# A change to a kernel

A Trainium2 kernel in raw Bass. Each change is traced through the code before it is run; then its result is given, and at the end why.

## The inputs

From the reference program:

~~~python
kernel_name = 'mk_decoder_postln_d1_seqx_r4_81aeb2'
~~~

The reference program's inputs, by name, type and shape:

~~~text
x: float32 [8, 112, 256]
ctx_1024: float32 [8, 375, 256]
mask_1x1xSxS2_ik0: int32 [1, 1, 112, 375]
L0_attn_w_qkv: float32 [256, 3072]
L0_attn_w_out: float32 [1024, 256]
L0_attn_b_out: float32 [256]
L0_xattn_Wq: float32 [256, 256]
L0_xattn_bq: float32 [256]
L0_xattn_Wk: float32 [256, 256]
L0_xattn_bk: float32 [256]
L0_xattn_Wv: float32 [256, 256]
L0_xattn_bv: float32 [256]
L0_xattn_Wo: float32 [256, 256]
L0_xattn_bo: float32 [256]
L0_ffn_up: float32 [8, 512, 256]
L0_ffn_gate: float32 [8, 512, 256]
L0_ffn_down: float32 [8, 256, 512]
L0_ffn_router: float32 [8, 256]
L0_ffn_w_up_s: float32 [512, 256]
L0_ffn_w_gate_s: float32 [512, 256]
L0_ffn_w_down_s: float32 [256, 512]
~~~

## The kernel

This version passes the check below. Parts that the changes do not touch are left out, as marked.

~~~python
from contextlib import ExitStack
import concourse.bass as bass
from concourse import mybir
dt = mybir.dt
F32, F32R, BF16, I32, U32 = dt.float32, dt.float32r, dt.bfloat16, dt.int32, dt.uint32
ALU = mybir.AluOpType
ACT = mybir.ActivationFunctionType
AX = mybir.AxisListType
B, S, C = 8, 112, 256
KC = C // 128
H = 16
D1 = 64
INNER = H * D1
G1 = 4
S2 = 375
KT = 3
SK = S2 // KT
D2 = C // H
VP = 32
E, HID = 8, 512
HT = HID // 128
T = B * S
TILE = 128
ROUTED_TILES = (T - E) // TILE + E
EPS = 1e-5
MASKED = 1e30
S2P = S2 + 1
PAIRS_H = H // 2
PARTS_K, PARTS_Q = (0, 1, 0, 1), (0, 0, 1, 1)
STACK_DMAS = len(PARTS_K) * 2
LAG = 3
PT_RING = 8
FEWEST_PAIRS = (T + 2 * TILE - 1) // (2 * TILE)
EXTRA_PAIRS = ROUTED_TILES // 2 - FEWEST_PAIRS
PAIRS = B // 2
def build(nc, a, out):
    ctx = ExitStack()
    with ctx:
        def sb(name, shape, d=F32):
            return ctx.enter_context(nc.sbuf_tensor(name, shape, d))
        def sem(name):
            return ctx.enter_context(nc.semaphore(name))
        def sems(name, n):
            return [sem(f"{name}_{j}") for j in range(n)]
        bank = [ctx.enter_context(nc.psum_tensor(f"bank{j}", [128, 512], F32)) for j in range(8)]
        slots_x = nc.dram_tensor("slots_x", (ROUTED_TILES * TILE, C), F32, kind="Internal").ap()
        slots_y = nc.dram_tensor("slots_y", (ROUTED_TILES * TILE, C), F32, kind="Internal").ap()
        k_parts = nc.dram_tensor("k_parts", (2, 2, C, S2P), F32, kind="Internal").ap()
        q_parts = nc.dram_tensor("q_parts", (2, 2, C, S), F32, kind="Internal").ap()
        ident = sb("ident", [128, 128])
# ... lines 51 to 65 left out
        UG, DN = KC * 2 * HID, HT * C
        ARENA = E * (UG + DN)
        with ExitStack() as upper:
            upper.enter_context(nc.sbuf_tensor("lower_half", [128, ARENA // 2], F32))
            kst = upper.enter_context(nc.sbuf_tensor("kst", [128, 2, PAIRS_H, S2P], F32R))
            qst = upper.enter_context(nc.sbuf_tensor("qst", [128, 2, PAIRS_H, S], F32R))
            p2_more = upper.enter_context(nc.sbuf_tensor("p2_more", [S, 4, S2], F32))
            pT2 = upper.enter_context(nc.sbuf_tensor("pT2", [128, PT_RING, KT, S], F32))
        arena = sb("arena", [128, ARENA])
        top = [0]
        def carve(n):
            top[0] += n
            assert top[0] <= ARENA // 2 or top[0] - n >= ARENA // 2 and top[0] <= ARENA
            return arena[:, top[0] - n:top[0]]
# ... lines 80 to 97 left out
        mid = sb("mid", [128, 1, 2 * KC * S2])
# ... lines 99 to 107 left out
        p2_all = sb("p2", [128, 4 * S2])
# ... lines 109 to 135 left out
        ends = sb("ends", [128, E + 1])
# ... lines 137 to 139 left out
        steps7 = sb("steps7", [128, 7])
        eidx = sb("eidx", [128, E])
        tiles_i = sb("tiles_i", [1, ROUTED_TILES])
        past = sb("past", [1, ROUTED_TILES, E - 1])
        expertf = sb("expertf", [1, ROUTED_TILES])
        expert = sb("expert", [1, ROUTED_TILES], I32)
        taken = sb("taken", [1, EXTRA_PAIRS])
        extraf = sb("extraf", [1, 1])
        extra_i = sb("extra_i", [1, 1], I32)
        xs = sb("xs", [128, 2, C])
        xsT = sb("xsT", [128, 2, KC, 128])
        lgT = mid[0:E, 0, 0:T]
        hr = mid[:, 0, 0:2 * HID].rearrange("p (b n) -> p b n", b=2)
        hrT = sb("hrT", [128, 2, HT, 128])
        gr = p2_all[:, 2 * C:2 * C + HID]
        yr = p2_all[:, 0:2 * C].rearrange("p (b n) -> p b n", b=2)
        ysh = v2_all[0:S, 0:B * C].rearrange("p (b n) -> p b n", b=B)
        ygat = xres
        mv3 = sb("mv3", [S, B, 2])
        st3 = sb("st3", [S, B, 6])
        ve3 = sb("ve3", [S, B])
        rs3 = sb("rs3", [S, B])
# ... lines 162 to 166 left out
        zeroed = sem("zeroed")
# ... lines 168 to 198 left out
        y2, st2, ag2, ve2, rstd2, x2_done, x2_kept = (sem(n) for n in ("y2", "st2", "ag2", "ve2", "rstd2", "x2_done", "x2_kept"))
        x2t_pe, x2t_sb = sem("x2t_pe"), sem("x2t_sb")
        lgt_sb = sem("lgt_sb")
        s_logit, s_route, s_incl, s_eload = sem("s_logit"), sem("s_route"), sem("s_incl"), sem("s_eload")
        sh_gu, sh_g, sh_h, sh_y, sh_ysb = (sem(n) for n in ("sh_gu", "sh_g", "sh_h", "sh_y", "sh_ysb"))
        scattered, gathered = sem("scattered"), sems("gathered", B)
        xs_loaded, ys_stored = sems("xs_loaded", 2), sems("ys_stored", 2)
        xst_pe, xst_sb, gu_pe, g_sb, h_sb, ht_pe, ht_sb, yr_pe, yr_sb = (
            sem(n) for n in ("xst_pe", "xst_sb", "gu_pe", "g_sb", "h_sb", "ht_pe", "ht_sb", "yr_pe", "yr_sb"))
        sum3, stats3, aggr3, ve3s, rstd3, done3, stored = sem("sum3"), sem("stats3"), sem("aggr3"), sem("ve3s"), sem("rstd3"), sem("done3"), sem("stored")
        PE_S1, PE_J1, PE_T1, PE_U1, PE_W1 = bank[0:2], bank[2:4], bank[4], bank[5:7], bank[7]
        PE_S2, PE_T2, PE_V2, PE_M2, PE_J2 = bank[0:3], bank[3:5], bank[5], bank[6], bank[7]
        def head1(g, n):
            return 2 * G1 * (g // 2) + 2 * n + g % 2
        def heads_done(b, h):
            return b * (H // 4) + (h // 4 + 1)
        def over_batches(eng, step):
            for p in range(2):
                step(p, p, 0, p == 0, False)
            with eng.Fori(1, PAIRS - 1) as i:
                for p in range(2):
                    step(i * 2 + p, p, i, False, False)
            for p in range(2):
                step(B - 2 + p, p, PAIRS - 1, False, p == 1)
        def late(b):
            return isinstance(b, int) and b >= B - 2
        def wait_ring(eng, h, b, first):
            if h >= PT_RING:
                eng.wait_ge(pv2, 4 * b + (h - PT_RING) // 4 + 1)
            elif not first:
                eng.wait_ge(pv2, 4 * b + (h + H - PT_RING) // 4 + 1 - 4)
        ROUTE_ONEHOT, ROUTE_SLOTS, ROUTE_EXPERTS = 4, 21, 27
        def routed_pairs(eng):
            eng.wait_ge(s_route, ROUTE_EXPERTS)
            return eng.value_load(extra_i[0:1, 0:1], min_val=0, max_val=EXTRA_PAIRS) + FEWEST_PAIRS
        block = ctx.enter_context(nc.Block())
        @block.sync
        def _(sp):
            sp.dma_start(xT[0], a["xT"][0]).then_inc(xT_loaded[0], 16)
            half = INNER // 2
            for n, start, size in (("v0", 4 * half, half), ("v1", 5 * half, half), ("q", 0, INNER), ("k", INNER, INNER)):
# ... lines 240 to 243 left out
            for j, n in enumerate(("b_out", "bv", "bo")):
                sp.dma_start(rows[:, j, :], a[n].to_broadcast([128, C])).then_inc(w_loaded["small"], 16)
            sp.dma_start(mask_i[:], a["mask"]).then_inc(w_loaded["mask"], 16)
            sp.dma_start(cols[:, 0, :], a["bq"]).then_inc(w_loaded["small"], 16)
# ... lines 248 to 255 left out
            def load_xT(b, p, i):
                sp.wait_ge(proj1[5], b - 1)
                sp.dma_start(xT[p], a["xT"][b]).then_inc(xT_loaded[p], 16)
            with sp.Fori(1, PAIRS) as i:
                for p in range(2):
                    load_xT(i * 2 + p, p, i)
            sp.wait_ge(consts, 3)
            for t in range(ROUTED_TILES):
                sp.dma_start(slots_x[t * TILE:(t + 1) * TILE, :], zeros[:]).then_inc(zeroed, 16)
            for t in range(2 * FEWEST_PAIRS, ROUTED_TILES):
                sp.dma_start(slots_y[t * TILE:(t + 1) * TILE, :], zeros[:]).then_inc(zeroed, 16)
            def load_ctx(b, p):
                sp.wait_ge(v_pe, (b - 2) * KT + KT)
                sp.dma_start(ctxT[:, p], a["ctxT"][b]).then_inc(ctx_loaded[p], 16)
            queries = (PARTS_Q, q_lo, 1, q_stored, q_parts, q_hl, qst, qst_loaded)
            keys = (PARTS_K, k_lo, KC, k_stored, k_parts, k_hl, kst, kst_loaded)
            def store_parts(which, b, p):
                _, split, per_batch, parts_stored, held, src, _, _ = which
                sp.wait_ge(split, b * per_batch + per_batch)
                sp.dma_start(held[p].rearrange("c (m x) n -> x c m n", x=128), src[:].bitcast(F32)).then_inc(parts_stored, 16)
# ... lines 276 to 291 left out
            def stage2(b, p, i, first, last):
# ... lines 293 to 296 left out
                if p == 0:
                    sp.dma_start(ug[:, bass.ds(i, 1)], a["ug"][bass.ds(i, 1)].rearrange("e p k n -> p e k n")).then_inc(w_experts, 16)
                else:
                    sp.dma_start(dn[:, bass.ds(i, 1)], a["dn"][bass.ds(i, 1)].rearrange("e p k n -> p e k n")).then_inc(w_experts, 16)
            store_parts(queries, 0, 0)
            store_parts(keys, 0, 0)
# ... lines 303 to 307 left out
            sp.wait_ge(wout1, B)
            over_batches(sp, stage2)
            sp.wait_ge(pv2, 4 * B)
            for e in range(E // 2, E):
                sp.dma_start(ug[:, e], a["ug"][e]).then_inc(w_experts, 16)
                sp.dma_start(dn[:, e], a["dn"][e]).then_inc(w_experts, 16)
            def load_tile(t, p, first):
                if not first:
                    sp.wait_ge(xst_pe, t - 1)
                sp.dma_start(xs[:, p], slots_x[bass.ds(t * TILE, TILE), :]).then_inc(xs_loaded[p], 16)
            def store_tile(t, p):
                sp.wait_ge(yr_sb, t + 1)
                sp.dma_start(slots_y[bass.ds(t * TILE, TILE), :], yr[:, p]).then_inc(ys_stored[p], 16)
            sp.wait_ge(scattered, 16 * B)
            for p in range(2):
                load_tile(p, p, True)
            pairs = routed_pairs(sp)
            with sp.Fori(0, pairs - 1) as i:
                for p in range(2):
                    load_tile(i * 2 + 2 + p, p, False)
                for p in range(2):
                    store_tile(i * 2 + p, p)
            for p in range(2):
                store_tile(pairs * 2 - 2 + p, p)
            parts = ((0, B // 2), (B // 2, B - 2), (B - 2, B))
            for start, end in parts:
                sp.wait_ge(done3, end)
                sp.dma_start(out[start:end].rearrange("b s c -> s b c"), ygat[:, start:end]).then_inc(stored, 16)
            sp.wait_ge(stored, 16 * len(parts))
        @block.gpsimd
        def _(g):
            g.memset(ident[:], 0.0).then_inc(consts, 1)
            g.memset(minus_half[:], -0.5).then_inc(consts, 1)
            g.memset(zeros[:], 0.0).then_inc(consts, 1)
# ... lines 342 to 362 left out
            def copy_x1(b, p, first):
                g.wait_ge(x1_done, b + 1)
                if not first:
                    g.wait_ge(x1t_pe, b - 1)
                    g.wait_ge(xb2, b - 1)
                g.sem_inc(pause, 1)
                g.tensor_copy(x1c[:, p], xres[:, b]).then_inc(x1c_done, 1)
# ... lines 370 to 389 left out
            def add_bo(b, p):
                g.wait_ge(x1c_done, b + 1)
                if not (isinstance(b, int) and b < 2):
                    g.wait_ge(y2, b - 1)
                g.tensor_tensor(xb[:, p], x1c[:, p], rows[0:S, 2], ALU.add).then_inc(xb2, 1)
# ... lines 395 to 403 left out
            def tail(b, p):
                g.wait_ge(ve2, b + 1)
                g.tensor_tensor(rstd[:, p:p + 1], veps[:, p:p + 1], minus_half[:], ALU.pow).then_inc(rstd2, 1)
                g.wait_ge(x2_done, b + 1)
                g.sem_inc(pause, 1)
                g.tensor_copy(xres[:, b], x2c[:, p]).then_inc(x2_kept, 1)
            add_bo(0, 0)
            copy_x1(2, 0, False)
            split_q(1, False)
            over_batches(g, stage2)
            tail(B - 1, 1)
            g.wait_ge(s_route, ROUTE_SLOTS)
            g.wait_ge(zeroed, 16 * (ROUTED_TILES + 2 * EXTRA_PAIRS))
            g.wait_ge(x2_kept, B)
            for b in range(B):
                g.indirect_dma_start(slots_x, bass.IndirectOffsetOnAxis(slot[:, b:b + 1], 0), xres[:, b], None).then_inc(scattered, 16)
            pairs = routed_pairs(g)
            for p in range(2):
                g.wait_ge(ys_stored[p], pairs * 16)
            g.sem_inc(pause, 1)
            for b in range(B):
                g.indirect_dma_start(ygat[:, b], None, slots_y, bass.IndirectOffsetOnAxis(slot[:, b:b + 1], 0)).then_inc(gathered[b], 16)
            for half in range(2):
                g.wait_ge(ve3s, half + 1)
                cut = slice(4 * half, 4 * half + 4)
                g.tensor_tensor(rs3[:, cut], ve3[:, cut], minus_half[:].to_broadcast([S, 4]), ALU.pow).then_inc(rstd3, 1)
        @block.tensor
        def _(pe):
            def project1(c, b, p, i, first):
                if c == 0:
                    pe.wait_ge(xT_loaded[p], (i + 1) * 16)
                if first and c in (0, 1, 2, 4):
                    pe.wait_ge(w_loaded[("v0", "v1", "q", None, "k")[c]], 16)
                if c >= 2:
                    pe.wait_ge(evac1[c - 2], b + 1)
                elif not first:
                    pe.wait_ge(evac1[c + 4], b)
                J = PE_J1[c % 2]
# ... lines 442 to 452 left out
            def score1(pair, b, p, first):
                pe.wait_ge(evac1[5 if pair else 4], b + 1)
                pe.wait_ge(evac1[3 if pair else 2], b + 1)
                for g in range(2):
                    if pair:
# ... lines 458 to 504 left out
            M = PE_M2
            def turn_x1(b, p, M=PE_M2):
                pe.wait_ge(x1c_done, b + 1)
                for k in range(KC):
                    mm = pe.transpose(M[:, k * S:(k + 1) * S], x1c[:, p, k * 128:(k + 1) * 128], ident[0:S, 0:S])
                mm.then_inc(x1t_pe, 1)
# ... lines 511 to 541 left out
            def first_of_stage2(c):
                J = PE_J1[c % 2]
# ... lines 544 to 624 left out
            def turn_o(b):
                pe.wait_ge(ot2, b + 1)
                for n in range(4):
                    mm = pe.transpose(M[0:S, n * 128:(n + 1) * 128], oT2[:, n, :], ident[:])
                mm.then_inc(on_pe, 1)
            def turn_on(b):
                pe.wait_ge(on_sb, b + 1)
                for k in range(KC):
                    mm = pe.transpose(M[:, k * S:(k + 1) * S], o2[:, k * 128:(k + 1) * 128], ident[0:S, 0:S])
                mm.then_inc(ont_pe, 1)
            def out2(b):
                pe.wait_ge(ont_sb, b + 1)
                for k in range(KC):
                    mm = pe.matmul(M[0:S, 0:C], on2T[:, k, :], wx[:, 3, k, :], start=(k == 0), stop=(k == KC - 1))
                mm.then_inc(wo_pe, 1)
            def turn_x2(b, p):
                pe.wait_ge(x2_done, b + 1)
                for k in range(KC):
                    mm = pe.transpose(M[:, k * S:(k + 1) * S], x2c[:, p, k * 128:(k + 1) * 128], ident[0:S, 0:S])
                mm.then_inc(x2t_pe, 1)
# ... lines 645 to 652 left out
                def turn_x1_next():
                    if isinstance(b, int) and b < 2:
                        pe.wait_ge(q_sb, b + 2)
                    else:
                        pe.wait_ge(x2t_sb, b - 1)
                    turn_x1(b + 2, p)
                def turn_o_prev():
                    if late(b):
                        pe.wait_ge(x2t_sb, b - 1)
                    else:
                        pe.wait_ge(q_sb, b + 3)
                    turn_o(b - 1)
# ... lines 665 to 690 left out
            def logits_t(b, n, bk):
                pe.wait_ge(x2t_sb, b + n)
                for k in range(KC):
                    mm = pe.matmul(bk[0:E, 0:n * S], routerT[:, k, :], x2T[:, k, b * S:(b + n) * S],
                                   start=(k == 0), stop=(k == KC - 1))
                mm.then_inc(s_logit, 1)
            def shared(n, part):
                if part == 0 and n >= 2:
                    pe.wait_ge(sh_h, n - 1)
                grp, m = n // HT, n % HT
                for k in range(KC):
                    mm = pe.matmul(bank[2 + 2 * (n % 2) + part][:, 0:4 * S], ugs[:, k, part * HID + m * 128:part * HID + (m + 1) * 128],
                                   x2T[:, k, grp * 4 * S:(grp + 1) * 4 * S], start=(k == 0), stop=(k == KC - 1))
                mm.then_inc(sh_gu, 1)
            def shared_down(grp):
                pe.wait_ge(sh_h, (grp + 1) * HT)
                for n in range(4):
                    b = grp * 4 + n
                    if b >= 2:
                        pe.wait_ge(sh_ysb, b - 1)
                    for m in range(HT):
                        mm = pe.matmul(bank[6 + b % 2][0:S, 0:C], hTs[:, m, n * S:(n + 1) * S], dns[:, m, :],
                                       start=(m == 0), stop=(m == HT - 1))
                    mm.then_inc(sh_y, 1)
# ... lines 715 to 726 left out
            for b in range(B):
                if b in (0, B - 1):
                    pe.wait_ge(lgt_sb, 2 if b == 0 else 3)
                mm = pe.transpose(bank[6][0:S, b * E:(b + 1) * E], lgT[:, b * S:(b + 1) * S], ident[0:E, 0:E])
            mm.then_inc(s_logit, 1)
# ... lines 732 to 738 left out
                shared(n, 0)
                shared(n, 1)
            shared_down(0)
            for n in (5, 6):
                shared(n, 0)
                shared(n, 1)
            pairs = routed_pairs(pe)
            XB, GB, UB, HB, YB = bank[0], bank[2:4], bank[4:6], bank[1], bank[6]
            def head_tile(t, p, i, first):
                pe.wait_ge(xs_loaded[p], (i + 1) * 16)
                if not first:
                    pe.wait_ge(xst_sb, t)
                for k in range(KC):
                    mm = pe.transpose(XB[:, k * 128:(k + 1) * 128], xs[:, p, k * 128:(k + 1) * 128], ident[:])
                mm.then_inc(xst_pe, 1)
            def gate(t, p, e, early):
                pe.wait_ge(xst_sb, t + 1)
                if not early:
                    pe.wait_ge(h_sb, t - 1)
                for k in range(KC):
                    mm = pe.matmul(GB[p][:, :], xsT[:, p, k, :], arena[:, bass.ds(e[k], HID)], start=(k == 0), stop=(k == KC - 1))
                mm.then_inc(gu_pe, 1)
            def up(t, p, e):
                for k in range(KC):
                    mm = pe.matmul(UB[p][:, :], xsT[:, p, k, :], arena[:, bass.ds(e[KC + k], HID)], start=(k == 0), stop=(k == KC - 1))
                mm.then_inc(gu_pe, 1)
            def turn_h(t, p, first):
                pe.wait_ge(h_sb, t + 1)
                if not first:
                    pe.wait_ge(ht_sb, t)
                for m in range(HT):
                    mm = pe.transpose(HB[:, m * 128:(m + 1) * 128], hr[:, p, m * 128:(m + 1) * 128], ident[:])
                mm.then_inc(ht_pe, 1)
            def down(t, p, e, first):
                pe.wait_ge(ht_sb, t + 1)
                if not first:
                    pe.wait_ge(yr_sb, t)
                else:
                    pe.wait_ge(sh_ysb, B)
                for m in range(HT):
                    mm = pe.matmul(YB[:, 0:C], hrT[:, p, m, :], arena[:, bass.ds(e[m], C)], start=(m == 0), stop=(m == HT - 1))
                mm.then_inc(yr_pe, 1)
            def of_expert(t, offsets):
                e = pe.value_load(expert[0:1, bass.ds(t, 1)], min_val=0, max_val=E - 1)
                return [pe.snap(e * (UG + DN) + o) for o in offsets]
            def gates_ups(t):
                return of_expert(t, [part * HID + k * 2 * HID for part in range(2) for k in range(KC)])
            def downs(t):
                return of_expert(t, [UG + m * C for m in range(HT)])
            last = pairs * 2 - 1
            head_tile(0, 0, 0, True)
            e = gates_ups(0)
            shared(7, 0)
            shared(7, 1)
            pe.wait_ge(w_experts, 32 * E)
            pe.wait_ge(sh_h, 7)
            gate(0, 0, e, True)
            shared_down(1)
            up(0, 0, e)
            head_tile(1, 1, 0, False)
            e, d = gates_ups(1), downs(0)
            gate(1, 1, e, True)
            turn_h(0, 0, True)
            up(1, 1, e)
            head_tile(2, 0, 1, False)
            down(0, 0, d, True)
            def step(t, p, i):
                e = gates_ups(t + 1)
                gate(t + 1, 1 - p, e, False)
                d = downs(t)
                turn_h(t, p, False)
                up(t + 1, 1 - p, e)
                if i is not None:
                    head_tile(t + 2, p, i + 1, False)
                down(t, p, d, False)
            with pe.Fori(0, pairs - 2) as i:
                step(i * 2 + 1, 1, i)
                step(i * 2 + 2, 0, i + 1)
            step(last - 2, 1, pairs - 2)
            step(last - 1, 0, None)
            d = downs(last)
            turn_h(last, 1, False)
            down(last, 1, d, False)
        @block.scalar
        def _(act):
            def evac_v(c, b, p, first):
                act.wait_ge(proj1[c], b + 1)
                if not first:
                    act.wait_ge(pv1[1], b - 1)
                act.activation(v1[p][:, 512 * c:512 * (c + 1)], PE_J1[c][0:S, :], ACT.Copy).then_inc(evac1[c], 1)
            def exps(g, b, first):
                act.wait_ge(max1, b * 4 + (g + 1))
# ... lines 831 to 836 left out
                e.then_inc(exp1[g], 1)
            def evac_o(half, b, p, early):
                act.wait_ge(pv1[half], b + 1)
                if half == 0 and not early:
                    act.wait_ge(wout1, b - 1)
                act.activation(oT1[p][:, 4 * half:4 * half + 4, :],
                               PE_U1[half][:, 0:4 * S].rearrange("p (k n) -> p k n", k=4), ACT.Copy).then_inc(ot1[half], 1)
            def evac_k(m, b, first, J=PE_J2):
                act.wait_ge(k_pe, b * KC + (m + 1))
                if m == 0 and not first:
                    act.wait_ge(k_stored, b * 16)
                act.activation(k_hl[:, 0, m, 0:S2], J[:, 0:S2], ACT.Identity, bias=cols[:, 1, m:m + 1]).then_inc(k_hi, 1)
            def turn_evac(kind, b, p, M=PE_M2):
                if kind == "x1":
                    act.wait_ge(x1t_pe, b + 1)
                    act.activation(x1T[:], M[:, 0:KC * S].rearrange("p (k n) -> p k n", k=KC), ACT.Copy).then_inc(x1t_sb, 1)
                if kind == "on":
                    act.wait_ge(ont_pe, b + 1)
                    act.activation(on2T[:], M[:, 0:KC * S].rearrange("p (k n) -> p k n", k=KC), ACT.Copy).then_inc(ont_sb, 1)
                if kind == "x2":
                    act.wait_ge(x2t_pe, b + 1)
                    act.activation(x2T[:, :, bass.ds(b * S, S)], M[:, 0:KC * S].rearrange("p (k n) -> p k n", k=KC),
                                   ACT.Copy).then_inc(x2t_sb, 1)
            for c in range(2):
                evac_v(c, 0, 0, True)
# ... lines 862 to 879 left out
            def exps2(h, b):
                act.wait_ge(max2[h % 4], heads_done(b, h))
                act.activation(p2[h % 8], p2[h % 8], ACT.Exp, bias=nm2[:, h:h + 1], scale=-1.0).then_inc(exp2[h % 4], 1)
            def evac_pt(h, b, first):
                act.wait_ge(turn2[h % 4], heads_done(b, h))
                wait_ring(act, h, b, first)
                act.activation(pT2[0:SK, h % PT_RING], PE_T2[h % 2][0:SK, 0:KT * S].rearrange("p (k n) -> p k n", k=KT),
                               ACT.Copy).then_inc(pt2[h % 4], 1)
            turn_evac("x1", 1, 1)
            for m in range(KC):
# ... lines 890 to 911 left out
            def evac_logits(n, b0, b1, bk):
                act.wait_ge(s_logit, n)
                act.activation(lgT[:, b0 * S:b1 * S], bk[0:E, 0:(b1 - b0) * S], ACT.Copy).then_inc(lgt_sb, 1)
            def shared_silu(n):
                act.wait_ge(sh_gu, 2 * n + 1)
                if n >= 1:
                    act.wait_ge(sh_h, n)
                act.activation(gs[:], bank[2 + 2 * (n % 2)][:, 0:4 * S], ACT.Silu).then_inc(sh_g, 1)
            evac_logits(1, 0, 4, bank[0])
            turn_evac("on", B - 1, 1)
            evac_logits(2, 4, B - 1, bank[1])
            shared_silu(0)
            turn_evac("x2", B - 1, 1)
            for n in range(1, 2 * HT):
                shared_silu(n)
            def tile_ahead(t, p):
                act.wait_ge(gu_pe, t * 2 + 3)
                act.wait_ge(h_sb, t + 1)
                act.activation(gr[:], bank[2 + 1 - p][:], ACT.Silu).then_inc(g_sb, 1)
                act.wait_ge(ht_pe, t + 1)
                act.activation(hrT[:, p], bank[1][:].rearrange("p (k n) -> p k n", k=HT), ACT.Copy).then_inc(ht_sb, 1)
            pairs = routed_pairs(act)
            act.wait_ge(gu_pe, 1)
            act.wait_ge(sh_h, 2 * HT)
            act.activation(gr[:], bank[2][:], ACT.Silu).then_inc(g_sb, 1)
            tile_ahead(0, 0)
            with act.Fori(0, pairs - 1) as i:
                tile_ahead(i * 2 + 1, 1)
                tile_ahead(i * 2 + 2, 0)
            act.wait_ge(ht_pe, pairs * 2)
            act.activation(hrT[:, 1], bank[1][:].rearrange("p (k n) -> p k n", k=HT), ACT.Copy).then_inc(ht_sb, 1)
        @block.vector
        def _(v):
            def evac_qk(c, b, p, first):
                v.wait_ge(proj1[c], b + 1)
                if not first:
                    v.wait_ge(scores1[3], b - 1)
                dst = (qT if c < 4 else kT)[p][:, 4 * (c % 2):4 * (c % 2) + 4, :]
                v.tensor_scalar(dst, PE_J1[c % 2][:, 0:4 * S].rearrange("p (k n) -> p k n", k=4),
                                D1 ** -0.5 if c < 4 else 1.0, None, ALU.mult).then_inc(evac1[c], 1)
            def rowmax(g, b, first):
                v.wait_ge(scores1[g], b + 1)
                if not first:
                    v.wait_ge(exp1[g], b)
                v.tensor_reduce(nm1[:, G1 * g:G1 * g + G1], PE_S1[g % 2][0:S, 0:G1 * S].rearrange("p (k n) -> p k n", k=G1),
                                AX.X, ALU.max, negate=True).then_inc(max1, 1)
            def normalise(g, b):
                c = slice(G1 * g, G1 * g + G1)
                v.wait_ge(exp1[g], b + 1)
                v.reciprocal(rc1[:, c], rs1[:, c]).then_inc(rcp1, 1)
                v.wait_ge(rcp1, b * 4 + (g + 1))
                v.tensor_tensor(p1[g], p1[g], rc1[:, c].unsqueeze(2).to_broadcast([S, G1, S]), ALU.mult).then_inc(norm1, 1)
            def evac_pt(g, b, first):
                v.wait_ge(turn1, b * 4 + (g + 1))
                if not first:
                    v.wait_ge(pv1[g // 2], b)
                v.tensor_copy(pT1[g], PE_T1[0:S, 0:G1 * S].rearrange("p (k n) -> p k n", k=G1)).then_inc(pt1, 1)
            def layernorm_a(src, done, added, b, p, sy, ss, sa, sv):
# ... lines 970 to 977 left out
                v.wait_ge(sa, b + 1)
                v.tensor_scalar(veps[:, p:p + 1], mv[:, p, 1:2], EPS, None, ALU.add).then_inc(sv, 1)
            def ln1_a(b, p):
                layernorm_a(PE_W1[0:S, 0:C], wout1, xb1, b, p, y1, st1, ag1, ve1)
            def ln1_b(b, p):
                v.wait_ge(rstd1, b + 1)
                v.tensor_scalar(xres[:, b], ybuf[:, p], mv[:, p, 0:1], rstd[:, p:p + 1], ALU.subtract, ALU.mult).then_inc(x1_done, 1)
            def mask_bias():
                v.wait_ge(w_loaded["mask"], 16)
                v.tensor_scalar(mask0[:], mask_i[:], 0.0, None, ALU.is_equal).then_inc(prep, 1)
                v.wait_ge(prep, 1)
                v.tensor_reduce(allm[:], mask0[:], AX.X, ALU.min).then_inc(prep, 1)
                v.wait_ge(prep, 2)
                v.tensor_scalar(anym[:], allm[:], -1.0, 1.0, ALU.mult, ALU.add).then_inc(prep, 1)
                v.wait_ge(prep, 3)
                v.wait_ge(consts, 6)
                v.tensor_scalar(anyw[:], ones[:], anym[:], None, ALU.mult).then_inc(prep, 1)
                v.tensor_scalar(bias[:], mask0[:], anym[:], MASKED, ALU.mult, ALU.mult).then_inc(prep, 1)
            def query_scale():
                v.wait_ge(q_any, 1)
                v.tensor_scalar(qscale[:], PE_W1[:, 0:S], -D2 ** -0.5, None, ALU.mult).then_inc(prep, 1)
# ... lines 999 to 1006 left out
            def split_k(m, b, J=PE_J2):
                v.wait_ge(k_hi, b * KC + (m + 1))
                v.scalar_tensor_tensor(out=k_hl[:, 1, m, 0:S2], in0=J[:, 0:S2], scalar=cols[:, 1, m:m + 1],
                                       in1=k_hl[:, 0, m, 0:S2].bitcast(F32), op0=ALU.add, op1=ALU.subtract).then_inc(k_lo, 1)
            def evac_v(t, b, p, first, J=PE_J2):
                v.wait_ge(v_pe, b * KT + (t + 1))
                if not first and t == 0:
                    v.wait_ge(pv2, 4 * b - 4)
                v.tensor_tensor(v2[:, p, t, :, 0:D2], J[0:SK, 0:C].rearrange("p (h d) -> p h d", h=H),
                                rows[0:SK, 1, :].rearrange("p (h d) -> p h d", h=H), ALU.add).then_inc(v_sb, 1)
# ... lines 1017 to 1072 left out
            def evac_pt2(h, b, first):
                v.wait_ge(turn2[h % 4], heads_done(b, h))
                wait_ring(v, h, b, first)
                v.tensor_copy(pT2[0:SK, h % PT_RING], PE_T2[h % 2][0:SK, 0:KT * S].rearrange("p (k n) -> p k n", k=KT)).then_inc(pt2[h % 4], 1)
            def evac_ot(b, first):
                v.wait_ge(pv2, 4 * b + 4)
                if not first:
                    v.wait_ge(on_pe, b)
                v.tensor_copy(oT2[:], PE_V2[:, 0:4 * S].rearrange("p (k n) -> p k n", k=4)).then_inc(ot2, 1)
# ... lines 1082 to 1088 left out
            def ln2_a(b, p):
                layernorm_a(PE_M2[0:S, 0:C], wo_pe, xb2, b, p, y2, st2, ag2, ve2)
            def ln2_b(b, p, early):
                v.wait_ge(rstd2, b + 1)
                if not early:
                    v.wait_ge(x2t_pe, b - 1)
                    v.wait_ge(x2_kept, b - 1)
                v.tensor_scalar(x2c[:, p], ybuf[:, p], mv[:, p, 0:1], rstd[:, p:p + 1], ALU.subtract, ALU.mult).then_inc(x2_done, 1)
# ... lines 1097 to 1129 left out
            def shared_product(k):
                v.wait_ge(sh_g, k + 1)
                v.wait_ge(sh_gu, 2 * k + 2)
                v.tensor_tensor(hTs[:, k % HT, :], gs[:], bank[3 + 2 * (k % 2)][:, 0:4 * S], ALU.mult).then_inc(sh_h, 1)
            n = [0]
            def chain(ins):
                n[0] += 1
                ins.then_inc(s_route, 1)
                v.wait_ge(s_route, n[0])
            v.wait_ge(s_logit, 3)
            v.tensor_copy(lgT[:, (B - 1) * S:B * S], bank[7][0:E, 0:S]).then_inc(lgt_sb, 1)
            shared_product(0)
            v.wait_ge(s_logit, 4)
# ... lines 1143 to 1164 left out
            for e in range(E):
                if e == 0:
                    v.tensor_copy(ends[:, 1:2], ntile[:, 0:1]).then_inc(s_eload, 1)
                else:
                    v.wait_ge(s_eload, e)
                    v.tensor_tensor(ends[:, e + 1:e + 2], ends[:, e:e + 1], ntile[:, e:e + 1], ALU.add).then_inc(s_eload, 1)
            v.wait_ge(s_eload, E)
            shared_product(3)
# ... lines 1173 to 1177 left out
            chain(v.tensor_scalar(slot[:], slotf[:], -1.0, None, ALU.add))
            assert n[0] == ROUTE_SLOTS
            chain(v.tensor_tensor(past[:], tiles_i[:].unsqueeze(2).to_broadcast([1, ROUTED_TILES, E - 1]),
                                  ends[0:1, 1:E].unsqueeze(1).to_broadcast([1, ROUTED_TILES, E - 1]), ALU.is_ge))
            chain(v.tensor_reduce(expertf[:], past[:], AX.X, ALU.add))
            chain(v.tensor_copy(expert[:], expertf[:]))
            chain(v.tensor_tensor(taken[:], tiles_i[:].rearrange("a (n two) -> a n two", two=2)[:, FEWEST_PAIRS:, 0],
                                  ends[0:1, E:E + 1].to_broadcast([1, EXTRA_PAIRS]), ALU.is_lt))
            chain(v.tensor_reduce(extraf[:], taken[:], AX.X, ALU.add))
            chain(v.tensor_copy(extra_i[:], extraf[:]))
            assert n[0] == ROUTE_EXPERTS
            def shared_sum(b):
                v.wait_ge(sh_y, b + 1)
                v.tensor_tensor(ysh[:, b], bank[6 + b % 2][0:S, 0:C], xres[:, b], ALU.add).then_inc(sh_ysb, 1)
            v.wait_ge(x2_kept, B)
            for b in range(4):
                shared_sum(b)
            for k in range(4, 7):
                if k == 4:
                    v.wait_ge(sh_y, 4)
                shared_product(k)
            def evac_x(t, p, early):
                v.wait_ge(xst_pe, t + 1)
                if not early:
                    v.wait_ge(gu_pe, t * 2 - 2)
                v.tensor_copy(xsT[:, p], bank[0][:, 0:KC * 128].rearrange("p (k n) -> p k n", k=KC)).then_inc(xst_sb, 1)
            def product(t, p, early):
                v.wait_ge(g_sb, t + 1)
                v.wait_ge(gu_pe, t * 2 + 2)
                if not early:
                    v.wait_ge(ht_pe, t - 1)
                v.tensor_tensor(hr[:, p], gr[:], bank[4 + p][:], ALU.mult).then_inc(h_sb, 1)
            def evac_y(t, p, i, early):
                v.wait_ge(yr_pe, t + 1)
                if not early:
                    v.wait_ge(ys_stored[p], i * 16)
                v.tensor_copy(yr[:, p], bank[6][:, 0:C]).then_inc(yr_sb, 1)
            evac_x(0, 0, True)
            shared_product(7)
            for b in range(4, B):
                shared_sum(b)
            product(0, 0, True)
            evac_x(1, 1, True)
            product(1, 1, True)
            evac_x(2, 0, False)
            evac_y(0, 0, 0, True)
            product(2, 0, False)
            evac_x(3, 1, False)
            evac_y(1, 1, 0, True)
            pairs = routed_pairs(v)
            with v.Fori(1, pairs - 1) as i:
                for p in range(2):
                    product(i * 2 + 1 + p, 1 - p, False)
                    evac_x(i * 2 + 2 + p, p, False)
                    evac_y(i * 2 + p, p, i, False)
            product(pairs * 2 - 1, 1, False)
            evac_y(pairs * 2 - 2, 0, pairs - 1, False)
            evac_y(pairs * 2 - 1, 1, pairs - 1, False)
            def final(b):
                v.tensor_scalar(ygat[:, b], ysh[:, b], mv3[:, b, 0:1], rs3[:, b:b + 1], ALU.subtract, ALU.mult).then_inc(done3, 1)
            for n in range(B + 2):
                if n < B:
                    v.wait_ge(gathered[n], 16)
                    v.tensor_tensor(ysh[:, n], ysh[:, n], ygat[:, n], ALU.add).then_inc(sum3, 1)
# ... lines 1242 to 1247 left out
                if n in (5, 9):
                    half = (n - 5) // 4
                    v.wait_ge(aggr3, 4 * half + 4)
                    v.tensor_scalar(ve3[:, 4 * half:4 * half + 4], mv3[:, 4 * half:4 * half + 4, 1], EPS, None, ALU.add).then_inc(ve3s, 1)
            for b in range(B):
                if b % 4 == 0:
                    v.wait_ge(rstd3, b // 4 + 1)
                final(b)
def kernel(**inputs):
# ... lines 1257 to 1259 left out
    g = {k: np.asarray(v) for k, v in inputs.items()}
    def tiles(w):
        return np.ascontiguousarray(w.reshape(-1, 128, w.shape[1]).transpose(1, 0, 2))
    def per_batch(x):
        return np.ascontiguousarray(x.transpose(0, 2, 1).reshape(B, KC, 128, -1).transpose(0, 2, 1, 3))
    gates = list(g["L0_ffn_gate"]) + [g["L0_ffn_w_gate_s"]]
    ups = list(g["L0_ffn_up"]) + [g["L0_ffn_w_up_s"]]
    downs = list(g["L0_ffn_down"]) + [g["L0_ffn_w_down_s"]]
# ... lines 1268 to 1288 left out
    aps = {n: nc.dram_tensor("in_" + n, v.shape, dt.from_np(v.dtype), kind="ExternalInput").ap() for n, v in arrays.items()}
    out = nc.dram_tensor("out_x", (B, S, C), F32, kind="ExternalOutput").ap()
# ... lines 1291 to 1294 left out
~~~

## The check

Each version is built for the chip and then run in the instruction-level simulator with its race detector on. The run must end, and the outputs must be finite and agree with the reference within bounds. A version can fail by a data race, a semaphore race, a deadlock, NaN or inf, wrong values, a read of memory that it has not written, or a refusal by the build. The simulator fills memory that was never written with NaN and refuses most reads of bytes that still belong to an earlier tile.

## Change 1, to the kernel above

~~~diff
--- before.py
+++ after.py
@@ -30,8 +30,8 @@
 STACK_DMAS = len(PARTS_K) * 2
 LAG = 3
 PT_RING = 8
-FEWEST_PAIRS = (T + 2 * TILE - 1) // (2 * TILE)
-EXTRA_PAIRS = ROUTED_TILES // 2 - FEWEST_PAIRS
+FEWEST_TILES = -(-T // TILE)
+EXTRA_TILES = ROUTED_TILES - FEWEST_TILES
 PAIRS = B // 2
 def build(nc, a, out):
     ctx = ExitStack()
@@ -143,16 +143,16 @@
         past = sb("past", [1, ROUTED_TILES, E - 1])
         expertf = sb("expertf", [1, ROUTED_TILES])
         expert = sb("expert", [1, ROUTED_TILES], I32)
-        taken = sb("taken", [1, EXTRA_PAIRS])
+        taken = sb("taken", [1, EXTRA_TILES])
         extraf = sb("extraf", [1, 1])
         extra_i = sb("extra_i", [1, 1], I32)
-        xs = sb("xs", [128, 2, C])
-        xsT = sb("xsT", [128, 2, KC, 128])
+        xs = sb("xs", [128, C])
+        xsT = sb("xsT", [128, KC, 128])
         lgT = mid[0:E, 0, 0:T]
-        hr = mid[:, 0, 0:2 * HID].rearrange("p (b n) -> p b n", b=2)
-        hrT = sb("hrT", [128, 2, HT, 128])
+        hr = mid[:, 0, 0:HID]
+        hrT = sb("hrT", [128, HT, 128])
         gr = p2_all[:, 2 * C:2 * C + HID]
-        yr = p2_all[:, 0:2 * C].rearrange("p (b n) -> p b n", b=2)
+        yr = p2_all[:, 0:C]
         ysh = v2_all[0:S, 0:B * C].rearrange("p (b n) -> p b n", b=B)
         ygat = xres
         mv3 = sb("mv3", [S, B, 2])
@@ -202,7 +202,7 @@
         s_logit, s_route, s_incl, s_eload = sem("s_logit"), sem("s_route"), sem("s_incl"), sem("s_eload")
         sh_gu, sh_g, sh_h, sh_y, sh_ysb = (sem(n) for n in ("sh_gu", "sh_g", "sh_h", "sh_y", "sh_ysb"))
         scattered, gathered = sem("scattered"), sems("gathered", B)
-        xs_loaded, ys_stored = sems("xs_loaded", 2), sems("ys_stored", 2)
+        xs_loaded, ys_stored = sem("xs_loaded"), sem("ys_stored")
         xst_pe, xst_sb, gu_pe, g_sb, h_sb, ht_pe, ht_sb, yr_pe, yr_sb = (
             sem(n) for n in ("xst_pe", "xst_sb", "gu_pe", "g_sb", "h_sb", "ht_pe", "ht_sb", "yr_pe", "yr_sb"))
         sum3, stats3, aggr3, ve3s, rstd3, done3, stored = sem("sum3"), sem("stats3"), sem("aggr3"), sem("ve3s"), sem("rstd3"), sem("done3"), sem("stored")
@@ -228,9 +228,9 @@
             elif not first:
                 eng.wait_ge(pv2, 4 * b + (h + H - PT_RING) // 4 + 1 - 4)
         ROUTE_ONEHOT, ROUTE_SLOTS, ROUTE_EXPERTS = 4, 21, 27
-        def routed_pairs(eng):
+        def routed_tiles(eng):
             eng.wait_ge(s_route, ROUTE_EXPERTS)
-            return eng.value_load(extra_i[0:1, 0:1], min_val=0, max_val=EXTRA_PAIRS) + FEWEST_PAIRS
+            return eng.value_load(extra_i[0:1, 0:1], min_val=0, max_val=EXTRA_TILES) + FEWEST_TILES
         block = ctx.enter_context(nc.Block())
         @block.sync
         def _(sp):
@@ -262,7 +262,7 @@
             sp.wait_ge(consts, 3)
             for t in range(ROUTED_TILES):
                 sp.dma_start(slots_x[t * TILE:(t + 1) * TILE, :], zeros[:]).then_inc(zeroed, 16)
-            for t in range(2 * FEWEST_PAIRS, ROUTED_TILES):
+            for t in range(FEWEST_TILES, ROUTED_TILES):
                 sp.dma_start(slots_y[t * TILE:(t + 1) * TILE, :], zeros[:]).then_inc(zeroed, 16)
             def load_ctx(b, p):
                 sp.wait_ge(v_pe, (b - 2) * KT + KT)
@@ -311,24 +311,22 @@
             for e in range(E // 2, E):
                 sp.dma_start(ug[:, e], a["ug"][e]).then_inc(w_experts, 16)
                 sp.dma_start(dn[:, e], a["dn"][e]).then_inc(w_experts, 16)
-            def load_tile(t, p, first):
-                if not first:
-                    sp.wait_ge(xst_pe, t - 1)
-                sp.dma_start(xs[:, p], slots_x[bass.ds(t * TILE, TILE), :]).then_inc(xs_loaded[p], 16)
-            def store_tile(t, p):
+            def load_tile(t):
+                sp.dma_start(xs[:], slots_x[bass.ds(t * TILE, TILE), :]).then_inc(xs_loaded, 16)
+            def store_tile(t):
                 sp.wait_ge(yr_sb, t + 1)
-                sp.dma_start(slots_y[bass.ds(t * TILE, TILE), :], yr[:, p]).then_inc(ys_stored[p], 16)
+                sp.dma_start(slots_y[bass.ds(t * TILE, TILE), :], yr).then_inc(ys_stored, 16)
             sp.wait_ge(scattered, 16 * B)
-            for p in range(2):
-                load_tile(p, p, True)
-            pairs = routed_pairs(sp)
-            with sp.Fori(0, pairs - 1) as i:
-                for p in range(2):
-                    load_tile(i * 2 + 2 + p, p, False)
-                for p in range(2):
-                    store_tile(i * 2 + p, p)
-            for p in range(2):
-                store_tile(pairs * 2 - 2 + p, p)
+            load_tile(0)
+            sp.wait_ge(xst_pe, 1)
+            load_tile(1)
+            tiles = routed_tiles(sp)
+            with sp.Fori(0, tiles - 2) as t:
+                sp.wait_ge(xst_pe, t + 2)
+                load_tile(t + 2)
+                store_tile(t)
+            store_tile(tiles - 2)
+            store_tile(tiles - 1)
             parts = ((0, B // 2), (B // 2, B - 2), (B - 2, B))
             for start, end in parts:
                 sp.wait_ge(done3, end)
@@ -413,13 +411,11 @@
             over_batches(g, stage2)
             tail(B - 1, 1)
             g.wait_ge(s_route, ROUTE_SLOTS)
-            g.wait_ge(zeroed, 16 * (ROUTED_TILES + 2 * EXTRA_PAIRS))
+            g.wait_ge(zeroed, 16 * (ROUTED_TILES + EXTRA_TILES))
             g.wait_ge(x2_kept, B)
             for b in range(B):
                 g.indirect_dma_start(slots_x, bass.IndirectOffsetOnAxis(slot[:, b:b + 1], 0), xres[:, b], None).then_inc(scattered, 16)
-            pairs = routed_pairs(g)
-            for p in range(2):
-                g.wait_ge(ys_stored[p], pairs * 16)
+            g.wait_ge(ys_stored, routed_tiles(g) * 16)
             g.sem_inc(pause, 1)
             for b in range(B):
                 g.indirect_dma_start(ygat[:, b], None, slots_y, bass.IndirectOffsetOnAxis(slot[:, b:b + 1], 0)).then_inc(gathered[b], 16)
@@ -742,41 +738,41 @@
             for n in (5, 6):
                 shared(n, 0)
                 shared(n, 1)
-            pairs = routed_pairs(pe)
-            XB, GB, UB, HB, YB = bank[0], bank[2:4], bank[4:6], bank[1], bank[6]
-            def head_tile(t, p, i, first):
-                pe.wait_ge(xs_loaded[p], (i + 1) * 16)
+            tiles = routed_tiles(pe)
+            XB, GB, UB, HB, YB = bank[0], bank[2], bank[4], bank[1], bank[6]
+            def head_tile(t, first):
+                pe.wait_ge(xs_loaded, t * 16 + 16)
                 if not first:
                     pe.wait_ge(xst_sb, t)
                 for k in range(KC):
-                    mm = pe.transpose(XB[:, k * 128:(k + 1) * 128], xs[:, p, k * 128:(k + 1) * 128], ident[:])
+                    mm = pe.transpose(XB[:, k * 128:(k + 1) * 128], xs[:, k * 128:(k + 1) * 128], ident[:])
                 mm.then_inc(xst_pe, 1)
-            def gate(t, p, e, early):
+            def gate(t, e, first):
                 pe.wait_ge(xst_sb, t + 1)
-                if not early:
-                    pe.wait_ge(h_sb, t - 1)
+                if not first:
+                    pe.wait_ge(g_sb, t)
                 for k in range(KC):
-                    mm = pe.matmul(GB[p][:, :], xsT[:, p, k, :], arena[:, bass.ds(e[k], HID)], start=(k == 0), stop=(k == KC - 1))
+                    mm = pe.matmul(GB[:, :], xsT[:, k, :], arena[:, bass.ds(e[k], HID)], start=(k == 0), stop=(k == KC - 1))
                 mm.then_inc(gu_pe, 1)
-            def up(t, p, e):
+            def up(t, e):
                 for k in range(KC):
-                    mm = pe.matmul(UB[p][:, :], xsT[:, p, k, :], arena[:, bass.ds(e[KC + k], HID)], start=(k == 0), stop=(k == KC - 1))
+                    mm = pe.matmul(UB[:, :], xsT[:, k, :], arena[:, bass.ds(e[KC + k], HID)], start=(k == 0), stop=(k == KC - 1))
                 mm.then_inc(gu_pe, 1)
-            def turn_h(t, p, first):
+            def turn_h(t, first):
                 pe.wait_ge(h_sb, t + 1)
                 if not first:
                     pe.wait_ge(ht_sb, t)
                 for m in range(HT):
-                    mm = pe.transpose(HB[:, m * 128:(m + 1) * 128], hr[:, p, m * 128:(m + 1) * 128], ident[:])
+                    mm = pe.transpose(HB[:, m * 128:(m + 1) * 128], hr[:, m * 128:(m + 1) * 128], ident[:])
                 mm.then_inc(ht_pe, 1)
-            def down(t, p, e, first):
+            def down(t, e, first):
                 pe.wait_ge(ht_sb, t + 1)
-                if not first:
+                if first:
+                    pe.wait_ge(sh_ysb, B)
+                else:
                     pe.wait_ge(yr_sb, t)
-                else:
-                    pe.wait_ge(sh_ysb, B)
                 for m in range(HT):
-                    mm = pe.matmul(YB[:, 0:C], hrT[:, p, m, :], arena[:, bass.ds(e[m], C)], start=(m == 0), stop=(m == HT - 1))
+                    mm = pe.matmul(YB[:, 0:C], hrT[:, m, :], arena[:, bass.ds(e[m], C)], start=(m == 0), stop=(m == HT - 1))
                 mm.then_inc(yr_pe, 1)
             def of_expert(t, offsets):
                 e = pe.value_load(expert[0:1, bass.ds(t, 1)], min_val=0, max_val=E - 1)
@@ -785,40 +781,32 @@
                 return of_expert(t, [part * HID + k * 2 * HID for part in range(2) for k in range(KC)])
             def downs(t):
                 return of_expert(t, [UG + m * C for m in range(HT)])
-            last = pairs * 2 - 1
-            head_tile(0, 0, 0, True)
+            head_tile(0, True)
             e = gates_ups(0)
             shared(7, 0)
             shared(7, 1)
             pe.wait_ge(w_experts, 32 * E)
             pe.wait_ge(sh_h, 7)
-            gate(0, 0, e, True)
+            gate(0, e, True)
             shared_down(1)
-            up(0, 0, e)
-            head_tile(1, 1, 0, False)
-            e, d = gates_ups(1), downs(0)
-            gate(1, 1, e, True)
-            turn_h(0, 0, True)
-            up(1, 1, e)
-            head_tile(2, 0, 1, False)
-            down(0, 0, d, True)
-            def step(t, p, i):
+            up(0, e)
+            head_tile(1, False)
+            def step(t, first, last):
                 e = gates_ups(t + 1)
-                gate(t + 1, 1 - p, e, False)
+                gate(t + 1, e, False)
                 d = downs(t)
-                turn_h(t, p, False)
-                up(t + 1, 1 - p, e)
-                if i is not None:
-                    head_tile(t + 2, p, i + 1, False)
-                down(t, p, d, False)
-            with pe.Fori(0, pairs - 2) as i:
-                step(i * 2 + 1, 1, i)
-                step(i * 2 + 2, 0, i + 1)
-            step(last - 2, 1, pairs - 2)
-            step(last - 1, 0, None)
-            d = downs(last)
-            turn_h(last, 1, False)
-            down(last, 1, d, False)
+                turn_h(t, first)
+                up(t + 1, e)
+                if not last:
+                    head_tile(t + 2, False)
+                down(t, d, first)
+            step(0, True, False)
+            with pe.Fori(1, tiles - 2) as t:
+                step(t, False, False)
+            step(tiles - 2, False, True)
+            d = downs(tiles - 1)
+            turn_h(tiles - 1, False)
+            down(tiles - 1, d, False)
         @block.scalar
         def _(act):
             def evac_v(c, b, p, first):
@@ -924,22 +912,24 @@
             turn_evac("x2", B - 1, 1)
             for n in range(1, 2 * HT):
                 shared_silu(n)
-            def tile_ahead(t, p):
-                act.wait_ge(gu_pe, t * 2 + 3)
-                act.wait_ge(h_sb, t + 1)
-                act.activation(gr[:], bank[2 + 1 - p][:], ACT.Silu).then_inc(g_sb, 1)
+            def tile_silu(t, first):
+                act.wait_ge(gu_pe, t * 2 + 1)
+                if not first:
+                    act.wait_ge(h_sb, t)
+                act.activation(gr[:], bank[2][:], ACT.Silu).then_inc(g_sb, 1)
+            def evac_h(t, first):
                 act.wait_ge(ht_pe, t + 1)
-                act.activation(hrT[:, p], bank[1][:].rearrange("p (k n) -> p k n", k=HT), ACT.Copy).then_inc(ht_sb, 1)
-            pairs = routed_pairs(act)
-            act.wait_ge(gu_pe, 1)
-            act.wait_ge(sh_h, 2 * HT)
-            act.activation(gr[:], bank[2][:], ACT.Silu).then_inc(g_sb, 1)
-            tile_ahead(0, 0)
-            with act.Fori(0, pairs - 1) as i:
-                tile_ahead(i * 2 + 1, 1)
-                tile_ahead(i * 2 + 2, 0)
-            act.wait_ge(ht_pe, pairs * 2)
-            act.activation(hrT[:, 1], bank[1][:].rearrange("p (k n) -> p k n", k=HT), ACT.Copy).then_inc(ht_sb, 1)
+                if not first:
+                    act.wait_ge(yr_pe, t)
+                act.activation(hrT[:], bank[1][:].rearrange("p (k n) -> p k n", k=HT), ACT.Copy).then_inc(ht_sb, 1)
+            tiles = routed_tiles(act)
+            tile_silu(0, True)
+            tile_silu(1, False)
+            evac_h(0, True)
+            with act.Fori(1, tiles - 1) as t:
+                tile_silu(t + 1, False)
+                evac_h(t, False)
+            evac_h(tiles - 1, False)
         @block.vector
         def _(v):
             def evac_qk(c, b, p, first):
@@ -1181,8 +1171,7 @@
                                   ends[0:1, 1:E].unsqueeze(1).to_broadcast([1, ROUTED_TILES, E - 1]), ALU.is_ge))
             chain(v.tensor_reduce(expertf[:], past[:], AX.X, ALU.add))
             chain(v.tensor_copy(expert[:], expertf[:]))
-            chain(v.tensor_tensor(taken[:], tiles_i[:].rearrange("a (n two) -> a n two", two=2)[:, FEWEST_PAIRS:, 0],
-                                  ends[0:1, E:E + 1].to_broadcast([1, EXTRA_PAIRS]), ALU.is_lt))
+            chain(v.tensor_tensor(taken[:], tiles_i[:, FEWEST_TILES:], ends[0:1, E:E + 1].to_broadcast([1, EXTRA_TILES]), ALU.is_lt))
             chain(v.tensor_reduce(extraf[:], taken[:], AX.X, ALU.add))
             chain(v.tensor_copy(extra_i[:], extraf[:]))
             assert n[0] == ROUTE_EXPERTS
@@ -1196,43 +1185,39 @@
                 if k == 4:
                     v.wait_ge(sh_y, 4)
                 shared_product(k)
-            def evac_x(t, p, early):
+            def evac_x(t, first):
                 v.wait_ge(xst_pe, t + 1)
-                if not early:
-                    v.wait_ge(gu_pe, t * 2 - 2)
-                v.tensor_copy(xsT[:, p], bank[0][:, 0:KC * 128].rearrange("p (k n) -> p k n", k=KC)).then_inc(xst_sb, 1)
-            def product(t, p, early):
+                if not first:
+                    v.wait_ge(gu_pe, t * 2)
+                v.tensor_copy(xsT[:], bank[0][:, 0:KC * 128].rearrange("p (k n) -> p k n", k=KC)).then_inc(xst_sb, 1)
+            def product(t, first):
                 v.wait_ge(g_sb, t + 1)
                 v.wait_ge(gu_pe, t * 2 + 2)
-                if not early:
-                    v.wait_ge(ht_pe, t - 1)
-                v.tensor_tensor(hr[:, p], gr[:], bank[4 + p][:], ALU.mult).then_inc(h_sb, 1)
-            def evac_y(t, p, i, early):
+                if not first:
+                    v.wait_ge(ht_pe, t)
+                v.tensor_tensor(hr[:], gr[:], bank[4][:], ALU.mult).then_inc(h_sb, 1)
+            def evac_y(t, first):
                 v.wait_ge(yr_pe, t + 1)
-                if not early:
-                    v.wait_ge(ys_stored[p], i * 16)
-                v.tensor_copy(yr[:, p], bank[6][:, 0:C]).then_inc(yr_sb, 1)
-            evac_x(0, 0, True)
+                if not first:
+                    v.wait_ge(ys_stored, t * 16)
+                v.tensor_copy(yr[:], bank[6][:, 0:C]).then_inc(yr_sb, 1)
+            evac_x(0, True)
             shared_product(7)
             for b in range(4, B):
                 shared_sum(b)
-            product(0, 0, True)
-            evac_x(1, 1, True)
-            product(1, 1, True)
-            evac_x(2, 0, False)
-            evac_y(0, 0, 0, True)
-            product(2, 0, False)
-            evac_x(3, 1, False)
-            evac_y(1, 1, 0, True)
-            pairs = routed_pairs(v)
-            with v.Fori(1, pairs - 1) as i:
-                for p in range(2):
-                    product(i * 2 + 1 + p, 1 - p, False)
-                    evac_x(i * 2 + 2 + p, p, False)
-                    evac_y(i * 2 + p, p, i, False)
-            product(pairs * 2 - 1, 1, False)
-            evac_y(pairs * 2 - 2, 0, pairs - 1, False)
-            evac_y(pairs * 2 - 1, 1, pairs - 1, False)
+            product(0, True)
+            evac_x(1, False)
+            product(1, False)
+            evac_x(2, False)
+            evac_y(0, True)
+            tiles = routed_tiles(v)
+            with v.Fori(1, tiles - 2) as t:
+                product(t + 1, False)
+                evac_x(t + 2, False)
+                evac_y(t, False)
+            product(tiles - 1, False)
+            evac_y(tiles - 2, False)
+            evac_y(tiles - 1, False)
             def final(b):
                 v.tensor_scalar(ygat[:, b], ysh[:, b], mv3[:, b, 0:1], rs3[:, b:b + 1], ALU.subtract, ALU.mult).then_inc(done3, 1)
             for n in range(B + 2):
~~~

### Trace

1. The hunks in order.
 - Constants: T = 896, so FEWEST_TILES = 7. ROUTED_TILES = 888 // 128 + 8 = 14, so EXTRA_TILES = 7.
 - Buffers: `taken` becomes [1, 7]; `xs`, `xsT`, `hr`, `hrT` and `yr` lose their second slot; `gr` stays at p2 columns 512 to 1023.
 - Semaphores: `xs_loaded` and `ys_stored` become single.
 - `routed_tiles` replaces `routed_pairs`.
 - sync: zeroes slots_y tiles 7 to 13; loads and stores go per tile.
 - gpsimd: new `zeroed` and `ys_stored` thresholds.
 - tensor: gate uses bank 2, up uses bank 4; banks 0, 1 and 6 stay; the loop goes per tile.
 - scalar: `tile_silu` and `evac_h` replace `tile_ahead`; `act.wait_ge(sh_h, 2 * HT)` disappears.
 - vector: the `taken` operands, and `evac_x`, `product`, `evac_y` with new thresholds.

2. Can the tile count be wrong? Each token has one slot, and the sum of rounded-up expert counts is at least 7 and at most 14. `taken` compares `tiles_i[:, 7:]`, seven entries, with the total broadcast to [1, 7], and the sum gives total minus 7. The chain count is unchanged, so `ROUTE_EXPERTS` = 27 still holds. Odd totals are no longer rounded up to a whole pair, because nothing is paired. `zeroed` receives 14 + 7 DMAs, or 336, which equals 16 * (14 + 7). Tiles past the count are zeroed, and lower ones are stored. This closes.

3. `xs`, one slot. Load 0 is followed by `sp.wait_ge(xst_pe, 1)` and load 1. Trip t = 0 waits for xst_pe 2 before load 2; t = 4 waits for 6 before load 6. With 7 tiles the loop runs t = 0 to 4, loading up to tile 6. `xst_pe` t + 2 says the transposes of tile t + 1 have completed, so no load overwrites live data. Can two loads fill `xs_loaded` together? Transpose t follows `xs_loaded` >= 16t + 16, and load t + 1 follows that transpose. Only one load is in flight, so each partial count 16t + 16 on the shared semaphore can be met in only one way.

4. `yr` and `ys_stored`. `evac_y(t)` waits for ys_stored 16t, and store t waits for yr_sb t + 1. Store t + 1 therefore follows the landing of store t. gpsimd waits for 16 * tiles, which is every store. Ordered, with no semaphore race.

5. PSUM in the steady loop, t = 3.
 - `gate(4)` waits for g_sb 4, so the Silu of tile 3 has read bank 2.
 - `turn_h(3)` waits for h_sb 4 before `up(4)`, so the product of tile 3 has read bank 4. It also waits for ht_sb 3, freeing bank 1.
 - `head_tile(5)` waits for xst_sb 5, freeing bank 0.
 - `down(3)` waits for yr_sb 3, freeing bank 6.
 No two engines meet in a bank here.

6. SBUF in the steady loop. `evac_x(t)` waits for gu_pe 2t, which counts gates and ups 0 to t - 1, so xsT is free. `product(t)` waits for ht_pe t, freeing hr. `evac_h(t)` waits for yr_pe t, freeing hrT. `tile_silu(t)` waits for h_sb t, freeing gr for t >= 1. All four single slots are covered after the first tile.

7. Is there a cycle?
 - Tensor starts head 0, gate 0, up 0, head 1, then gate 1 (xst_sb 2, g_sb 1), turn 0 (h_sb 1), up 1, head 2, down 0.
 - Vector does product 0, evac_x 1, product 1, evac_x 2, evac_y 0. Product 1 needs gu_pe 4 and ht_pe 1, both ahead of down 0. evac_x 2 needs head 2, also ahead of it.
 - Scalar does silu 0, silu 1 (gu_pe 3), evac_h 0 (ht_pe 1).
 - Sync needs xst_pe 2 for load 2, then stores tile 0.
 - In a middle trip, head t + 2 precedes down t on tensor, while sync loads t + 2 before store t. No cycle appears.
 - At the end with tiles = 7: tensor steps 0 to 5, then turn 6 and down 6. Scalar does silu up to 6 and evac_h up to 6. Vector's loop runs t = 1 to 4, so product reaches 5, evac_x 6 and evac_y 4; the trailer does product 6, evac_y 5 and 6. Counts agree.

8. First uses of the banks. `gate(0)` writes bank 2 after sh_h 7; the shared product 6, on banks 2 and 3, has finished. Shared n = 7 uses banks 4 and 5. `up(0)` writes bank 4 after `shared_down(1)`, which waits for sh_h 8. `down` first waits for sh_ysb 8, freeing bank 6. Closed.

9. First use of `gr`. Formerly scalar waited for gu_pe 1 and then `sh_h` 8 before the Silu into `gr`. Now `tile_silu(0, True)` waits only for `gu_pe` 1. What does that still order? `gate(0)` precedes `shared_down(1)`, so gu_pe 1 implies sh_h 7 only. Thus `tile_silu(0)` can start while vector is still in `shared_product(7)`, which reads `gs[:]` and bank 5 and writes hTs. Scalar issued the Silu into `gs` for n = 7 just before, but that order says nothing about vector's read. Before, sh_h 8 stood exactly between that read and the write of `gr`.

10. Does the removed wait have work to do? Bank 2 needs none (step 8), and the tensor queue already separates the attention use of p2. The only thing sh_h 8 can protect is `gs` against the write of `gr`. The printed aliases reuse dead memory throughout: `gr` and `yr` lie in p2, `hr` and `lgT` in mid. The declaration of `gs` is among the left-out lines, so an overlap is not proven. If `gs` shares p2 columns from 512 to 1023, `tile_silu(0)` overwrites the operand of `shared_product(7)` with no order between them. If it is separate, the old wait was redundant. Other waits traced in this routed part each guard a real reuse, which makes the overlap somewhat likelier.

11. Operand legality. The Silu and copies read PSUM on scalar and vector and write SBUF in fp32. The matmul outputs are 512 fp32 columns at most, one bank, as the Trainium skill's PSUM page requires. `product` has one PSUM input. Indices stay within 14 tiles: sync loads at most t + 2 = 13.

12. Weighing. The single-slot pipeline is consistent in counts, banks and waits, and no deadlock or wrong index was found. The one exposed place is the first write of `gr`, which lost its wait on the last shared product. That is a possible race on the bytes of `gs`, dependent on an undisplayed declaration. The forecast leans to a data race there, with a pass a substantial alternative.

Verdict before the run: it fails with a data race (chance of passing: 45 in 100).

### Result

The version passed the check.

## Why change 1 passed

A near version deadlocked:

~~~text
DeadlockException: Deadlock detected!
simulate(): machine quiescent with 5 timeline(s) still parked — deadlock:
  Core 0: SP waits for DVE, DVE waits for PE, PE waits for SP.
  The program has branches, so an instruction said to be still to come may never run.
  Core 0: SP is stuck at I-5771 (FusedRegOps, just before kernel.py:318): yr_sb (Sem242) is 0 and must be >= 1. DVE I-5609 (TensorCopy, kernel.py:1200) would add 1, but comes 2 instructions after I-5606, where DVE is stuck; 3 more instructions would add to it.
[cut]
~~~

From that version to this one:

~~~diff
--- before.py
+++ after.py
@@ -319,9 +319,12 @@
             sp.wait_ge(scattered, 16 * B)
             load_tile(0)
+            sp.wait_ge(xst_pe, 1)
+            load_tile(1)
             tiles = routed_tiles(sp)
-            with sp.Fori(0, tiles - 1) as t:
-                sp.wait_ge(xst_pe, t + 1)
-                load_tile(t + 1)
+            with sp.Fori(0, tiles - 2) as t:
+                sp.wait_ge(xst_pe, t + 2)
+                load_tile(t + 2)
                 store_tile(t)
+            store_tile(tiles - 2)
             store_tile(tiles - 1)
             parts = ((0, B // 2), (B // 2, B - 2), (B - 2, B))
~~~

The single-slot pipeline could most easily have locked up in the order of loads and stores on the sync queue. Tensor's `step(0, True, False)` runs `head_tile(2)` before `down(0)`, and vector runs `evac_x(2, False)` before `evac_y(0, True)`. Tile 0's output therefore appears only after tile 2 has been loaded.

The near version loads tiles 0 and 1, then in trip 0 parks in `store_tile(0)`, before load 2. Its message shows SP at `yr_sb` 0, needing 1. DVE is stuck before the `TensorCopy` that would add it, likely in `evac_x(2)`. PE waits for SP, likely in `head_tile(2)`, which needs `xs_loaded` 48 while two loads give 32. The printed part of the message names the cycle of engines but not those two waits.

The passing version adds `load_tile(1)` ahead of the loop, so each trip does `sp.wait_ge(xst_pe, t + 2)`, `load_tile(t + 2)` and only then `store_tile(t)`. Load 2 needs just the transposes of tiles 0 and 1. That `xst_pe` wait also keeps the one `xs` slot safe and leaves a single load in flight on `xs_loaded`. The rule that decides comes from the code: the sync queue's program order must put load t + 2 ahead of the wait for tile t's output.

The trace in hindsight. Steps 10 and 12 went wrong in what they concluded. Step 9 is true, and its ordering gap is real: `gu_pe` 1 follows `pe.wait_ge(sh_h, 7)`, so `tile_silu(0, True)` can run beside `shared_product(7)`. A race between these two in SBUF also needs common bytes. Step 10 admitted that an overlap was not proven, yet took other waits' usefulness as evidence of one, and step 12 leaned to a data race on that ground. No printed line places `gs` in `p2_all`. The printed accesses show no conflict: the Silu reads bank 2 and writes `gr`, while the product reads `gs` and bank 5 and writes `hTs`. On those lines the removed wait guarded nothing shown, so the finding should have stayed an open doubt below even odds. The passing run reported no race on `gr`; whether a chip agrees is not run.

Step 7 had already found the real risk and its closing order: `head_tile` t + 2 precedes `down` t, and sync loads t + 2 before it stores t. Its counts for seven tiles are correct, as are those of steps 2 to 4.

To carry over. When a software pipeline drops to one slot per buffer, follow the load and store order on the DMA queue against the compute engines' lookahead. Call a removed wait between two compute engines a data race only when printed lines show two unordered accesses to the same bytes, or in PSUM to the same bank and quadrant.
